# A change to a kernel

A Trainium2 kernel in raw Bass. Each change is traced through the code before it is run; then its result is given, and at the end why.

## The inputs

From the reference program:

~~~python
kernel_name = 'mk_recurrent_d1_jaxref_r8_ce7b84'
~~~

The reference program's inputs, by name, type and shape:

~~~text
L0_attn_x: float32 [8, 512, 128]
L0_attn_A: float32 [64, 64]
L0_attn_dt_A: float32 []
L0_attn_B_w: float32 [64, 128]
L0_attn_B_b: float32 [64]
L0_attn_C_w: float32 [64, 128]
L0_attn_C_b: float32 [64]
L0_attn_D_w: float32 [128, 64]
L0_attn_D_b: float32 [128]
L0_attn_conv_w: float32 [128, 1, 3]
L0_attn_conv_b: float32 [128]
L0_attn_gate_w: float32 [256, 128]
L0_attn_gate_b: float32 [256]
L0_attn_ln_in_g: float32 [128]
L0_attn_ln_in_b: float32 [128]
L0_attn_ln_st_g: float32 [64]
L0_attn_ln_st_b: float32 [64]
L0_ffn_ln_gamma: float32 [128]
L0_ffn_ln_beta: float32 [128]
L0_ffn_abel_w: float32 [128, 128]
L0_ffn_abel_b: float32 [128]
L0_ffn_moe_gate_w: float32 [128, 8]
L0_ffn_moe_gate_b: float32 [8]
L0_ffn_ew1: float32 [8, 128, 256]
L0_ffn_eb1: float32 [8, 256]
L0_ffn_ew2: float32 [8, 256, 128]
L0_ffn_eb2: float32 [8, 128]
L0_ffn_gens: float32 [3, 128, 128]
L0_ffn_gc_w: float32 [256, 1]
L0_ffn_gc_b: float32 [1]
~~~

## The kernel

This version passes the check below. Parts that the changes do not touch are left out, as marked.

~~~python
from contextlib import ExitStack
import concourse.bass as bass
from concourse import mybir
ALU = mybir.AluOpType
ACT = mybir.ActivationFunctionType
AX_X = mybir.AxisListType.X
F32 = mybir.dt.float32
BF16 = mybir.dt.bfloat16
F32R = mybir.dt.float32r
P = 128
EPS = 1e-5
SCALE_STEPS = 5
TAYLOR = 10
UNROLL = 8
SEG = 16
ROUNDS = 5
MAGIC_ROUNDS = 2
TOLERANCE = 1e-5
ROOT_TOLERANCE = 4e-3
ds = bass.ds
ROOT_SCALE = 0.375 ** 0.5
ROOT_MAGIC = float(0x5F3759DF - 3051435)
ROOT_LINEAR = -1.25 / ROOT_SCALE
ROOT_CONST = 1.875
def build(nc, I, out):
    NB, T, H = I["L0_attn_x"].shape
    S = I["L0_attn_A"].shape[0]
    E, _, F = I["L0_ffn_ew1"].shape
    NROT = I["L0_ffn_gens"].shape[0]
    K = F // P
    SUB = T // P
    NS = NB * SUB
    L = T // SEG
    assert NB * SEG == P and L % UNROLL == 0 and S == 64
    assert H == P and T % P == 0 and F % P == 0 and NROT + 1 == 4 and SUB == 4 and E == 8
    with ExitStack() as ctx:
        sems = {}
        def sem(name):
            if name not in sems:
                sems[name] = ctx.enter_context(nc.semaphore(name))
            return sems[name]
        def sb(name, shape, dt=F32):
            return ctx.enter_context(nc.sbuf_tensor(name, shape, dt))
        banks = [ctx.enter_context(nc.psum_tensor(f"bank{i}", [P, 512], F32)) for i in range(8)]
        ident = sb("ident", [P, P])
        ones = sb("ones", [P, P])
        shift = sb("shift", [P, P])
        shift2 = sb("shift2", [P, P])
        first_col = sb("first_col", [P, 1])
        center = sb("center", [S, S])
        iota_i = sb("iota_i", [P, NS * E], mybir.dt.int32)
        rank = sb("rank", [P, NS, E])
        eps_col = sb("eps_col", [P, 1])
        junk_col = sb("junk_col", [P, 1])
        cols = sb("cols", [P, 24])
        names = ["ln_in_g", "ln_in_b", "conv_b", "gate_b_in", "ln_gamma", "ln_beta", "B_b", "ln_st_g", "ln_st_b"]
        col = {n: cols[:, i:i + 1] for i, n in enumerate(names)}
        conv_w = cols[:, 10:13]
        conv_w1 = cols[:, 13:14]
        dt_col = cols[0:S, 14:15]
        row_mean = cols[:, 18:19]
        row_mean_b = cols[:, 19:20]
        half_gc_b = cols[:, 20:21]
        half_gate_b = cols[:, 21:22]
        C_b_col = cols[:, 15:16]
        eb1_col = sb("eb1_col", [P, E, K])
        eb1_rows = sb("eb1_rows", [E * K, P])
        rows = sb("rows", [1, 2 * P + E + 2])
        gc_w_row = rows[:, 0:2 * P]
        mgb_row = rows[:, 2 * P:2 * P + E]
        gc_b_row = rows[:, 2 * P + E:2 * P + E + 1]
        dt_row = rows[:, 2 * P + E + 1:2 * P + E + 2]
        bias_in = sb("bias_in", [3, 3, P])
        bias_rest = sb("bias_rest", [3, 2, 3, P])
        bias_part = sb("bias_part", [3, 2, 3, P], BF16)
        bias_mix = sb("bias_mix", [3, 3, P])
        bias_low = sb("bias_low", [3, 3, P])
        bias3 = sb("bias3", [3, 3, SUB, P], BF16)
        abel_b3, D_b3, gate_b3 = (bias3[:, i].rearrange("a s h -> a (s h)") for i in range(3))
        ones3 = sb("ones3", [3, P], BF16)
        bcast = sb("bcast", [P, 2 * P + E + 1])
        gc_w_all = bcast[:, 0:2 * P]
        mgb_all = bcast[:, 2 * P:2 * P + E]
        bias_src = sb("bias_src", [S, 2, P])
        bias_all = sb("bias_all", [P, 3, S])
        gate_w = sb("gate_w", [P, 2, P])
        gate_wT = sb("gate_wT", [P, 2, P])
        BC_w = sb("BC_w", [S, 2, P])
        B_wT = sb("B_wT", [P, S])
        C_wT = sb("C_wT", [P, 2, S])
        D_w = sb("D_w", [P, 2, S])
        D_wT = sb("D_wT", [P, 2, P])
        abel_in = sb("abel_in", [P, P])
        abel_w = [sb(name, [P, P], F32R)[:, :] for name in ("abel_high", "abel_rest")]
        router_w = sb("router_w", [P, E])
        ew1 = [sb(name, [P, E, F], F32R)[:, :, :] for name in ("ew1_high", "ew1_rest")]
        ew2 = sb("ew2", [P, E, K, P])
        eb2 = sb("eb2", [E, P])
        eb2T = sb("eb2T", [P, E])
        eb2r = sb("eb2r", [E, P])
        Mx = sb("Mx", [S, S])
        pick = sb("pick", [S, 2, P])
        Mrep = sb("Mrep", [P, 2, S])
        AbC = sb("AbC", [S, S])
        R23 = sb("R23", [P, P])
        Rall = sb("Rall", [P, P])
        X = sb("X", [P, NS, P])
        st = sb("st", [P, NS, 6])
        lnv = sb("lnv", [P, 8, NS])
        xpad = sb("xpad", [P, L + 2, P])
        xaT = sb("xaT", [P, NB, T])
        xf = sb("xf", [P, 2, NB, T], F32R)
        gi_all = sb("gi", [P, NB + 1, T])
        gi = gi_all[:, 1:, :]
        Dv = sb("Dv", [P, L, S])
        late = sb("late", [P, 2 * L * S])
        Wst = late[:, 0:L * S].rearrange("p (k n) -> p k n", n=S)
        csT = late[:, L * S:2 * L * S].rearrange("p (k n) -> p k n", n=P)
        CT = xaT[:, :, 0:2 * P].rearrange("p b (m n) -> p b m n", n=P)
        Rho = sb("Rho", [P, L + 1])
        hT = sb("hT", [P, 2, K, T])
        pulled = sb("pulled", [P, SUB, P])
        wdT_all = late[0:E, :].rearrange("e (q p) -> e q p", p=P)
        ew1_in = late[:, L * S:2 * L * S].rearrange("p (e f) -> p e f", e=E)
        ew2T = late[:, 0:E * F].rearrange("p (e k f) -> p e k f", e=E, k=K)
        ex = hT[:, :, :, :].rearrange("p a b c -> p (a b c)")
        XE, XT, EX, ET = (ex[:, i * 512:(i + 1) * 512].rearrange("p (m n) -> p m n", m=4) for i in range(4))
        pulled_cols = pulled[:, :, :].rearrange("p s h -> p (s h)")
        gens = pulled_cols[:, 0:NROT * P].rearrange("p (m n) -> p m n", m=NROT)
        A_in = pulled_cols[0:S, NROT * P:NROT * P + S]
        fx = xpad[:, :, :].rearrange("p a b -> p (a b)")[:, 0:4096]
        def buf(i):
            return fx[:, i * 512:(i + 1) * 512].rearrange("p (s h) -> p s h", s=SUB)
        abel, gate_t, silu_t, acc, diff, base, sc0, sc1 = (buf(i) for i in range(8))
        scaled = [sc0, sc1]
        dots = sb("dots", [P, 4, SUB])
        dot_a, dot_d, gc, gg = (dots[:, i] for i in range(4))
        zbuf = sb("zbuf", [P, 2, SUB, P])
        N_W = 19
        ident4 = ident[:, :].unsqueeze(1).broadcast_to([P, 4, P])
        mean, var, r1, nm1, rz, nmz, tmp, tmp2 = (lnv[:, i, :] for i in range(8))
        scratch = sb("scratch", [P, T])
        lg, oh1 = (scratch[:, i * NS * E:(i + 1) * NS * E].rearrange("p (q e) -> p q e", e=E) for i in range(2))
        oh2 = sb("oh2", [P, NS, E])
        wd = sb("wd", [P, NS, E])
        top = sb("top", [P, 7, NS])
        m1, m2, r_1, r_2, tw, w1, w2 = (top[:, i, :] for i in range(7))
        conv_order = list(range(1, NB)) + [0]
        group_order = [1, 2, 3, 0]
        def per_expert(ap):
            return ap.unsqueeze(2).broadcast_to([P, NS, E])
        def split_product(pe, o, a, b, start=True, stop=True):
            pe.matmul(o, a[0], b[0], start=start, stop=False)
            pe.matmul(o, a[0], b[1], start=False, stop=False)
            return pe.matmul(o, a[1], b[0], start=False, stop=stop)
        def conv_tile(n):
            return xaT[:, n, :].rearrange("p (k n) -> p k n", k=SUB)
        with nc.Block() as front:
            @front.sync
            def _(sp):
                def load(dst, src, name="weights_loaded"):
                    sp.dma_start(dst, src).then_inc(sem(name), 16)
                def as_col(name):
                    return I[name].rearrange("(p a) -> p a", a=1)
                load(gens, I["L0_ffn_gens"].rearrange("m p n -> p m n"), "expm_loaded")
                load(A_in, I["L0_attn_A"], "expm_loaded")
                load(dt_row, I["L0_attn_dt_A"], "expm_loaded")
                load(gate_w[:, :, :], I["L0_attn_gate_w"].rearrange("(j p) h -> p j h", p=P), "matrices_loaded")
                load(BC_w[:, 0, :], I["L0_attn_B_w"], "matrices_loaded")
                load(BC_w[:, 1, :], I["L0_attn_C_w"], "matrices_loaded")
                load(D_w[:, 0, :], I["L0_attn_D_w"], "matrices_loaded")
                load(D_w[:, 1, :], I["L0_attn_D_w"], "matrices_loaded")
                load(ew2[:, :, :, :], I["L0_ffn_ew2"].rearrange("e (k p) d -> p e k d", p=P), "ew2_loaded")
                load(col["ln_in_g"], as_col("L0_attn_ln_in_g"))
                load(col["ln_in_b"], as_col("L0_attn_ln_in_b"))
                load(col["conv_b"], as_col("L0_attn_conv_b"))
                load(conv_w, I["L0_attn_conv_w"].rearrange("h a k -> h (a k)"))
                load(col["gate_b_in"], I["L0_attn_gate_b"][P:2 * P].rearrange("(p a) -> p a", a=1))
                load(col["ln_gamma"], as_col("L0_ffn_ln_gamma"))
                load(col["ln_beta"], as_col("L0_ffn_ln_beta"))
                load(col["B_b"][0:S], as_col("L0_attn_B_b"))
                for half in (slice(0, S), slice(S, P)):
                    load(col["ln_st_g"][half], as_col("L0_attn_ln_st_g"))
                    load(col["ln_st_b"][half], as_col("L0_attn_ln_st_b"))
                    load(C_b_col[half], as_col("L0_attn_C_b"))
                load(eb2[:, :], I["L0_ffn_eb2"])
                load(eb1_rows[:, :], I["L0_ffn_eb1"].rearrange("e (k p) -> (e k) p", p=P))
                load(gc_w_row, I["L0_ffn_gc_w"].rearrange("p a -> a p"))
                load(mgb_row, I["L0_ffn_moe_gate_b"].rearrange("(a p) -> a p", a=1))
                load(gc_b_row, I["L0_ffn_gc_b"].rearrange("(a p) -> a p", a=1))
                for i in range(3):
                    load(bias_in[i:i + 1, 0, :], I["L0_ffn_abel_b"].rearrange("(a p) -> a p", a=1), "biases_loaded")
                    load(bias_in[i:i + 1, 1, :], I["L0_attn_D_b"].rearrange("(a p) -> a p", a=1), "biases_loaded")
                    load(bias_in[i:i + 1, 2, :], I["L0_attn_gate_b"][0:P].rearrange("(a p) -> a p", a=1), "biases_loaded")
                load(abel_in[:, :], I["L0_ffn_abel_w"], "small_loaded")
                load(router_w[:, :], I["L0_ffn_moe_gate_w"], "small_loaded")
                load(ew1_in[:, :, :], I["L0_ffn_ew1"].rearrange("e d f -> d e f"), "ew1_loaded")
            @front.gpsimd
            def _(pool):
                pool.memset(ident[:, :], 0.0).then_inc(sem("ident_zero"), 1)
                pool.wait_ge(sem("ident_zero"), 1)
                pool.affine_select(out=ident[:, :], in_=ident[:, :], compare_op=ALU.not_equal, fill=1.0, base=0,
                                   pattern=[[-1, P]], channel_multiplier=1).then_inc(sem("ident_ready"), 1)
                pool.memset(ones[:, :], 1.0).then_inc(sem("ones_ready"), 1)
                pool.memset(XE[:, 3, :], 0.0).then_inc(sem("expm_zero"), 1)
                pool.memset(XT[:, 3, :], 0.0).then_inc(sem("expm_zero"), 1)
                pool.memset(eps_col[:, :], EPS).then_inc(sem("eps_ready"), 1)
                pool.memset(shift[:, :], 0.0).then_inc(sem("shift_zero"), 1)
                pool.wait_ge(sem("shift_zero"), 1)
                pool.affine_select(out=shift[:, :], in_=shift[:, :], compare_op=ALU.not_equal, fill=1.0, base=1,
                                   pattern=[[-1, P]], channel_multiplier=1).then_inc(sem("shift_ones"), 1)
                pool.wait_ge(sem("shift_ones"), 1)
                pool.memset(shift[:, 0:P:SEG], 0.0)
                pool.memset(shift2[:, :], 0.0).then_inc(sem("shift2_zero"), 1)
                pool.wait_ge(sem("shift2_zero"), 1)
                pool.affine_select(out=shift2[:, :], in_=shift2[:, :], compare_op=ALU.not_equal, fill=1.0, base=2,
                                   pattern=[[-1, P]], channel_multiplier=1).then_inc(sem("shift2_ones"), 1)
                pool.wait_ge(sem("shift2_ones"), 1)
# ... lines 219 to 224 left out
                def split(high, low, value):
                    pool.tensor_copy(high, value).then_inc(sem("split_high"), 1)
                    parts.append(high)
                    pool.wait_ge(sem("split_high"), len(parts))
                    pool.tensor_tensor(low, value, high.bitcast(F32), ALU.subtract).then_inc(sem("split"), 1)
                def split_tile(n):
                    pool.wait_ge(sem("zT_used"), n + 1)
                    split(xf[:, 0, n, :], xf[:, 1, n, :], gi[:, n, :])
# ... lines 233 to 236 left out
                def bias_step(ins):
                    bias_steps.append(ins)
                    ins.then_inc(sem("bias_parts"), 1)
                    pool.wait_ge(sem("bias_parts"), len(bias_steps))
                def own(i, shape):
                    return ident[0:3, i:i + 1].unsqueeze(2).broadcast_to([3] + shape)
# ... lines 243 to 274 left out
                def z_transposes(n):
                    pe.wait_ge(sem("z_ready"), n + 1)
                    if n >= 2:
                        pe.wait_ge(sem("zT_used"), n - 1)
                    for s in range(SUB):
                        t = pe.transpose(banks[7 * (n % 2)][:, s * P:(s + 1) * P], zbuf[:, n % 2, s, :], ident[:, :])
                    t.then_inc(sem("zT"), 1)
                def ew2_transposes(q):
                    if q == 0:
                        pe.wait_ge(sem("ew2_loaded"), 16)
                    for i in range(4):
                        t = pe.transpose(banks[3 + q][:, i * P:(i + 1) * P], ew2[:, 2 * q + i // K, i % K, :], ident[:, :])
                    t.then_inc(sem("ew2_T"), 1)
                def gate_in(i):
                    pe.wait_ge(sem("conv"), i + 1)
                    if i < 2:
                        pe.wait_ge(sem("ew2T_copied"), i + 1)
                    else:
                        pe.wait_ge(sem("gate_read"), i - 1)
                    pe.matmul(banks[3 + i % 2][:, :], gate_wT[:, 1, :], xaT[:, conv_order[i], :], start=True, stop=True).then_inc(sem("gate_in"), 1)
                def tokens_product(bank, src, w, i, name):
                    g = group_order[i]
                    for k in range(8):
                        x = src[:, 2 * g + k // 4, (k % 4) * P:(k % 4 + 1) * P]
                        t = pe.matmul(banks[bank][:, k * S:(k + 1) * S], x, w, start=True, stop=True)
                    t.then_inc(sem(name), 1)
                def B_product(i):
                    pe.wait_ge(sem("gated"), min(2 * i + 3, NB))
                    if i >= 2:
                        pe.wait_ge(sem("B_copied"), i - 1)
                    elif i == 0:
                        pe.wait_ge(sem("ew2T_copied"), 3)
                        pe.wait_ge(sem("B_centred"), 1)
                    tokens_product(5 * (1 - i % 2), gi, B_wT[:, :], i, "B_proj")
                def ew2_rotation(q):
                    if q >= 2:
                        pe.wait_ge(sem("ew2r_ready"), q - 1)
                    for i in range(4 * q, 4 * q + 4):
                        t = pe.matmul(banks[1 + q % 2][:, (i % 4) * P:(i % 4 + 1) * P], ew2T[:, i // K, i % K, :], Rall[:, :], start=True, stop=True)
                    t.then_inc(sem("ew2_rotated"), 1)
                def router(n):
                    if n == 0:
                        pe.wait_ge(sem("small_loaded"), 32)
                        pe.wait_ge(sem("ew2T_copied"), 4)
                    pe.wait_ge(sem("zT_used"), n + 1)
                    for q in range(n * SUB, (n + 1) * SUB):
                        x = gi[:, n, (q % SUB) * P:(q % SUB + 1) * P]
                        t = pe.matmul(banks[6][:, q * E:(q + 1) * E], x, router_w[:, :], start=True, stop=True)
                    t.then_inc(sem("router"), 1)
# ... lines 324 to 425 left out
                def ew2_copy(q):
                    act.wait_ge(sem("ew2_T"), q + 1)
                    act.copy(ew2T[:, 2 * q:2 * q + 2, :, :], banks[3 + q][:, :].rearrange("p (e k f) -> p e k f", e=2, k=K)).then_inc(sem("ew2T_copied"), 1)
                def affine(n):
                    act.wait_ge(sem("zT"), n + 1)
                    z = banks[7 * (n % 2)][:, :]
                    act.activation(xpad[:, n * SUB + 1:(n + 1) * SUB + 1, :], z.rearrange("p (k n) -> p k n", k=SUB), ACT.Identity,
                                   bias=col["ln_in_b"], scale=col["ln_in_g"]).then_inc(sem("affine"), 1)
                    act.activation(gi[:, n, :], z, ACT.Identity, bias=col["ln_beta"], scale=col["ln_gamma"]).then_inc(sem("zT_used"), 1)
                def conv_centre(i):
                    n = conv_order[i]
                    act.wait_ge(sem("affine"), n + 1)
                    act.activation(conv_tile(n), xpad[:, n * SUB + 1:(n + 1) * SUB + 1, :], ACT.Identity, bias=col["conv_b"], scale=conv_w1)\
                       .then_inc(sem("conv_centre"), 1)
                def gate(i):
                    act.wait_ge(sem("router"), conv_order[i] + 1)
                    act.wait_ge(sem("split"), conv_order[i] + 2)
                    act.wait_ge(sem("gate_in"), i + 1)
                    act.activation(gi[:, conv_order[i], :], banks[3 + i % 2][:, :], ACT.Tanh, scale=0.5, bias=half_gate_b).then_inc(sem("gate_read"), 1)
                def rotated_copy(q):
                    act.wait_ge(sem("ew2_rotated"), q + 1)
                    act.copy(ew2[:, 2 * q:2 * q + 2, :, :], banks[1 + q % 2][:, :].rearrange("p (e k f) -> p e k f", e=2, k=K))\
                       .then_inc(sem("ew2r_ready"), 1)
# ... lines 449 to 518 left out
                def step(ins, name):
                    steps[name] += 1
                    ins.then_inc(sem(name), 1)
                    dve.wait_ge(sem(name), steps[name])
                def stats(n):
                    if n % 2 == 0:
                        dve.wait_ge(sem("x_loaded"), 64)
                    for s in range(SUB):
                        t = dve.bn_stats(st[:, n * SUB + s, :], X[:, n * SUB + s, :])
                    t.then_inc(sem("stats"), 1)
                def z_tile(n):
                    if n >= 2:
                        dve.wait_ge(sem("zT"), n - 1)
                    for s in range(SUB):
                        q = n * SUB + s
                        t = dve.tensor_scalar(zbuf[:, n % 2, s, :], X[:, q, :], rz[:, q:q + 1], nmz[:, q:q + 1], ALU.mult, ALU.add)
                    t.then_inc(sem("z_ready"), 1)
# ... lines 536 to 554 left out
                def gated(i):
                    n = conv_order[i]
                    dve.wait_ge(sem("gate_read"), i + 1)
                    dve.scalar_tensor_tensor(out=gi[:, n, :], in0=gi[:, n, :], scalar=1.0, in1=xaT[:, n, :], op0=ALU.add, op1=ALU.mult).then_inc(sem("gated"), 1)
                def B_copy(i):
                    g = group_order[i]
                    dve.wait_ge(sem("B_proj"), i + 1)
                    dve.tensor_tensor(Dv[:, g * 8:g * 8 + 8, :], banks[5 * (1 - i % 2)][:, :].rearrange("p (k n) -> p k n", n=S),
                                      bias_all[:, 2, :].unsqueeze(1).broadcast_to([P, 8, S]), ALU.add).then_inc(sem("B_copied"), 1)
# ... lines 564 to 662 left out
                def largest(logits, m, r, onehot):
                    step(dve.tensor_reduce(m, logits, AX_X, ALU.max), "routing_step")
                    step(dve.tensor_tensor(onehot, logits, per_expert(m), ALU.is_equal), "routing_step")
                    step(dve.tensor_tensor(onehot, onehot, rank[:, :, :], ALU.mult), "routing_step")
                    step(dve.tensor_reduce(r, onehot, AX_X, ALU.max), "routing_step")
                    step(dve.tensor_tensor(onehot, rank[:, :, :], per_expert(r), ALU.is_equal), "routing_step")
                dve.wait_ge(sem("router"), NB)
                dve.wait_ge(sem("rank_ready"), 1)
                step(dve.tensor_tensor(lg, banks[6][:, 0:NS * E].rearrange("p (s e) -> p s e", s=NS),
                                       mgb_all.unsqueeze(1).broadcast_to([P, NS, E]), ALU.add), "routing_step")
                B_copy(0)
                largest(lg, m1, r_1, oh1)
                B_copy(1)
                step(dve.scalar_tensor_tensor(out=wd[:, :, :], in0=oh1, scalar=-3e38, in1=lg, op0=ALU.mult, op1=ALU.add), "routing_step")
                largest(wd[:, :, :], m2, r_2, oh2[:, :, :])
                dve.tensor_tensor(w1, m1, m2, ALU.subtract).then_inc(sem("margin"), 1)
                B_copy(2)
                B_copy(3)
                dve.wait_ge(sem("margin_tanh"), 1)
                dve.tensor_scalar(w1, tw, 0.5, 0.5, ALU.mult, ALU.add)
                step(dve.tensor_scalar(w2, tw, -0.5, 0.5, ALU.mult, ALU.add), "routing_step")
                dve.tensor_tensor(oh1, oh1, per_expert(w1), ALU.mult)
                step(dve.tensor_tensor(oh2[:, :, :], oh2[:, :, :], per_expert(w2), ALU.mult), "routing_step")
                dve.tensor_tensor(wd[:, :, :], oh1, oh2[:, :, :], ALU.add).then_inc(sem("weights"), 1)
                dve.wait_ge(sem("B_copied"), 4)
                dve.wait_ge(sem("first_bias"), 1)
                dve.tensor_tensor(Dv[:, 0, :], Dv[:, 0, :], bias_all[:, 1, :], ALU.subtract)
        STEPS = ROUNDS * L
        TILE_STEPS = STEPS // NB
        HALVES = 4 * E
        assert STEPS == NB * TILE_STEPS and TILE_STEPS >= 18
        ring = sb("ring", [P, UNROLL, S])
        rs = sb("rs", [P, UNROLL])
        wT = sb("wT", [P, S])
        roots = sb("roots", [P, 4])
        q_now, y_now, z_now, w_now = (roots[:, i:i + 1] for i in range(4))
        guess = sb("guess", [P, 2, L + 1])
        guess_scale, guess_eps = guess[:, 0], guess[:, 1]
        z_all = sb("z_all", [P, L + 1])
        sqj = sb("sqj", [P, S])
        sqk = sb("sqk", [P, S])
        ends = sb("ends", [P, S])
        starts = sb("starts", [P, 5, S])
        start_now, new_old, kept_old, secant_x, secant_y = (starts[:, i] for i in range(5))
        secant = sb("secant", [P, 5])
        x_square, x_inverse, x_dot, x_offset, x_factor = (secant[:, i:i + 1] for i in range(5))
        gaps = sb("gaps", [P, S + L])
        below = sb("below", [P, S + L])
        close = sb("close", [P, 1])
        close1 = sb("close1", [1, 1])
        agreed = sb("agreed", [1, 1], mybir.dt.int32)
        HALF = UNROLL // 2
        PER = L + 1
        BASE = ROUNDS * PER
        psY, psS, psF = banks[0][:, 0:S], banks[0][:, S:3 * S], banks[0][0:1, 3 * S:3 * S + P]
        psN, psN2, psK = banks[0][:, S:2 * S], banks[0][:, 2 * S:3 * S], banks[0][:, 5 * S:6 * S]
        I32 = mybir.dt.int32
        def state(r, k):
            return Wst[:, k, :] if r == ROUNDS - 1 else ring[:, k % UNROLL, :]
        def cubic(dve, out, z, y, name, count):
            dve.scalar_tensor_tensor(out=w_now, in0=z, scalar=ROOT_LINEAR, in1=z, op0=ALU.add, op1=ALU.mult).then_inc(sem("root_w"), 1)
            dve.wait_ge(sem("root_w"), count)
            dve.scalar_tensor_tensor(out=out, in0=w_now, scalar=ROOT_CONST, in1=y, op0=ALU.add, op1=ALU.mult).then_inc(sem(name), 1)
        def square(dve, q, prev):
            return dve.tensor_tensor_reduce(sqj[:, :], prev, prev, ROOT_SCALE / S, ROOT_SCALE * EPS, ALU.mult, ALU.add, q)
        def first_guess(dve, count):
            dve.tensor_scalar(y_now.bitcast(I32), q_now.bitcast(I32), -0.5, ROOT_MAGIC, ALU.mult, ALU.add).then_inc(sem("root_y"), 1)
            dve.wait_ge(sem("root_y"), count)
            dve.scalar_tensor_tensor(out=z_now, in0=y_now, scalar=y_now, in1=q_now, op0=ALU.mult, op1=ALU.mult).then_inc(sem("root_z"), 1)
            dve.wait_ge(sem("root_z"), count)
        def root(dve, r, k, prev):
            turn = r * L + k
            rho = Rho[:, k:k + 1]
            if r < MAGIC_ROUNDS:
                square(dve, q_now, prev).then_inc(sem("norm"), 1)
                dve.wait_ge(sem("norm"), turn)
                first_guess(dve, turn)
                cubic(dve, rho, z_now, y_now, "root", turn)
            else:
                z = z_all[:, k:k + 1]
                dve.tensor_tensor_reduce(sqj[:, :], prev, prev, guess_scale[:, k:k + 1], guess_eps[:, k:k + 1], ALU.mult, ALU.add, z)\
                   .then_inc(sem("norm"), 1)
                dve.wait_ge(sem("norm"), turn)
                cubic(dve, rho, z, rho, "root", turn)
        def vector_step(dve, r, k):
            turn = r * PER + k + 1
            prev = state(r, k - 1) if k else start_now
            dve.wait_ge(sem("state"), turn)
            dve.transpose(wT[:, :], prev).then_inc(sem("state_T"), 1)
            if k == 0:
                if r == ROUNDS - 1:
                    dve.wait_ge(sem("expert_bias"), 2 * NB // 2)
                dve.wait_ge(sem("product"), turn)
                dve.tensor_tensor(state(r, 0), psY, Dv[:, 0, :], ALU.add).then_inc(sem("state"), 1)
                return
            root(dve, r, k, prev)
            dve.wait_ge(sem("root"), r * L + k)
            dve.wait_ge(sem("product"), turn)
            dve.scalar_tensor_tensor(out=state(r, k), in0=psY, scalar=Rho[:, k:k + 1], in1=Dv[:, k, :],
                                     op0=ALU.mult, op1=ALU.add).then_inc(sem("state"), 1)
        def vector_boundary(dve, r):
            turn = (r + 1) * PER
            last = state(r, L - 1)
            dve.wait_ge(sem("state"), turn)
            root(dve, r, L, last)
            dve.wait_ge(sem("root"), (r + 1) * L)
            dve.tensor_scalar(ends[:, :], last, Rho[:, L:L + 1], None, ALU.mult).then_inc(sem("state_T"), 1)
            if MAGIC_ROUNDS - 1 <= r < ROUNDS - 1:
                dve.scalar_tensor_tensor(out=guess_scale[:, 1:], in0=Rho[:, 1:], scalar=ROOT_SCALE / S, in1=Rho[:, 1:], op0=ALU.mult, op1=ALU.mult)
                dve.scalar_tensor_tensor(out=guess_eps[:, 1:], in0=Rho[:, 1:], scalar=ROOT_SCALE * EPS, in1=Rho[:, 1:], op0=ALU.mult, op1=ALU.mult)\
                   .then_inc(sem("guess"), 1)
            dve.wait_ge(sem("product"), turn)
            if r < 2:
                dve.tensor_copy(kept_old if r == 0 else secant_y, psN2)
                if r == 1:
                    dve.tensor_copy(new_old, psN)
                dve.tensor_copy(start_now, psN).then_inc(sem("state"), 1)
            elif r < ROUNDS - 1:
                dve.wait_ge(sem("secant"), 7 * (r - 2) + 5)
                dve.tensor_tensor_reduce(sqk[:, :], secant_x, psN2, x_inverse, x_offset, ALU.mult, ALU.add, x_factor).then_inc(sem("secant"), 1)
                dve.tensor_tensor(secant_y, psN, new_old, ALU.subtract).then_inc(sem("secant"), 1)
                dve.wait_ge(sem("secant"), 7 * (r - 2) + 7)
                if r == 2:
                    dve.tensor_copy(new_old, psN)
                dve.wait_ge(sem("secant"), 7 * (r - 2) + 6)
                dve.scalar_tensor_tensor(out=start_now, in0=secant_y, scalar=x_factor, in1=psN, op0=ALU.mult, op1=ALU.add).then_inc(sem("state"), 1)
            else:
                dve.tensor_tensor(gaps[:, 0:S], psN, start_now, ALU.subtract).then_inc(sem("gap"), 1)
            if MAGIC_ROUNDS - 1 <= r < ROUNDS - 1:
                dve.wait_ge(sem("guess"), r - MAGIC_ROUNDS + 2)
        def secant_part(dve, r, k):
            if r not in (2, 3):
                return
            if k == 1 and r == 3:
                dve.tensor_copy(secant_y, psK).then_inc(sem("kept"), 1)
            elif k == 2:
                if r == 3:
                    dve.wait_ge(sem("kept"), 1)
                dve.tensor_tensor(secant_x, secant_y, kept_old, ALU.subtract).then_inc(sem("secant"), 1)
            elif k == 3:
                dve.wait_ge(sem("secant"), 7 * (r - 2) + 1)
                dve.tensor_tensor_reduce(sqk[:, :], secant_x, secant_x, 1.0, 1e-30, ALU.mult, ALU.add, x_square).then_inc(sem("secant"), 1)
            elif k == 4:
                dve.wait_ge(sem("secant"), 7 * (r - 2) + 2)
                dve.reciprocal(x_inverse, x_square).then_inc(sem("secant"), 1)
            elif k == 5:
                dve.tensor_tensor_reduce(sqk[:, :], secant_x, secant_y, 1.0, 0.0, ALU.mult, ALU.add, x_dot).then_inc(sem("secant"), 1)
            elif k == 6:
                dve.wait_ge(sem("secant"), 7 * (r - 2) + 4)
                dve.wait_ge(sem("secant"), 7 * (r - 2) + 3)
                dve.scalar_tensor_tensor(out=x_offset, in0=x_dot, scalar=-1.0, in1=x_inverse, op0=ALU.mult, op1=ALU.mult).then_inc(sem("secant"), 1)
            elif k == 7 and r == 2:
                dve.tensor_copy(kept_old, secant_y).then_inc(sem("kept_moved"), 1)
        def vector_check(dve):
            dve.tensor_scalar(gaps[:, S:S + L], z_all[:, 1:L + 1], TOLERANCE / ROOT_TOLERANCE / ROOT_SCALE, -TOLERANCE / ROOT_TOLERANCE, ALU.mult, ALU.add)\
               .then_inc(sem("gap"), 1)
            dve.memset(ends[:, :], 0.0).then_inc(sem("cleared"), 1)
            dve.wait_ge(sem("gap"), 2)
            dve.tensor_scalar(below[:, :], gaps[:, :], TOLERANCE, None, ALU.is_le).then_inc(sem("check"), 1)
            dve.wait_ge(sem("check"), 1)
            dve.scalar_tensor_tensor(out=gaps[:, :], in0=gaps[:, :], scalar=-TOLERANCE, in1=below[:, :], op0=ALU.is_ge, op1=ALU.mult).then_inc(sem("check"), 1)
            dve.wait_ge(sem("check"), 2)
            dve.tensor_reduce(close[:, 0:1], gaps[:, :], AX_X, ALU.min).then_inc(sem("close_col"), 1)
            dve.wait_ge(sem("close_row"), 1)
            dve.tensor_reduce(close1[:, 0:1], psF, AX_X, ALU.min).then_inc(sem("check"), 1)
            dve.wait_ge(sem("check"), 3)
            dve.tensor_copy(agreed[:, :], close1[:, 0:1]).then_inc(sem("agreed"), 1)
        def tensor_step(pe, turn):
            pe.wait_ge(sem("state_T"), turn)
            pe.sem_inc(sem("tick"), 1)
            for c in range(2):
                for a in range(4):
                    q = slice(32 * a, 32 * a + 32)
                    t = pe.matmul(psY[q], wT[q, 32 * c:32 * c + 32], Mrep[q, c, :], start=(c == 0), stop=(c == 1))
            t.then_inc(sem("product"), 1)
        def tensor_boundary(pe, turn):
            pe.wait_ge(sem("state_T"), turn)
            pe.matmul(psN, shift[:, :], ends[:, :], start=True, stop=True)
            pe.matmul(psN2, shift2[:, :], ends[:, :], start=True, stop=True).then_inc(sem("product"), 1)
        def vector_round(dve, r):
            def step(turn, count, prev, u, d):
                dve.wait_ge(sem("state"), turn)
                dve.transpose(wT[:, :], prev).then_inc(sem("state_T"), 1)
                exact_root(count, prev, rs[:, u:u + 1])
                dve.wait_ge(sem("product"), turn)
                dve.scalar_tensor_tensor(out=ring[:, u, :], in0=psY, scalar=rs[:, u:u + 1], in1=d, op0=ALU.mult, op1=ALU.add)\
                   .then_inc(sem("state"), 1)
            def exact_root(count, prev, out):
                square(dve, q_now, prev).then_inc(sem("exact"), 1)
                dve.wait_ge(sem("exact"), 8 * count - 7)
                dve.tensor_scalar(y_now.bitcast(I32), q_now.bitcast(I32), -0.5, ROOT_MAGIC, ALU.mult, ALU.add).then_inc(sem("exact"), 1)
                dve.wait_ge(sem("exact"), 8 * count - 6)
                dve.scalar_tensor_tensor(out=z_now, in0=y_now, scalar=y_now, in1=q_now, op0=ALU.mult, op1=ALU.mult).then_inc(sem("exact"), 1)
                dve.wait_ge(sem("exact"), 8 * count - 5)
                dve.scalar_tensor_tensor(out=w_now, in0=z_now, scalar=ROOT_LINEAR, in1=z_now, op0=ALU.add, op1=ALU.mult).then_inc(sem("exact"), 1)
                dve.wait_ge(sem("exact"), 8 * count - 4)
                dve.scalar_tensor_tensor(out=x_dot, in0=w_now, scalar=ROOT_CONST, in1=y_now, op0=ALU.add, op1=ALU.mult).then_inc(sem("exact"), 1)
                dve.wait_ge(sem("exact"), 8 * count - 3)
                dve.scalar_tensor_tensor(out=z_now, in0=x_dot, scalar=x_dot, in1=q_now, op0=ALU.mult, op1=ALU.mult).then_inc(sem("exact"), 1)
                dve.wait_ge(sem("exact"), 8 * count - 2)
                dve.scalar_tensor_tensor(out=w_now, in0=z_now, scalar=ROOT_LINEAR, in1=z_now, op0=ALU.add, op1=ALU.mult).then_inc(sem("exact"), 1)
                dve.wait_ge(sem("exact"), 8 * count - 1)
                dve.scalar_tensor_tensor(out=out, in0=w_now, scalar=ROOT_CONST, in1=x_dot, op0=ALU.add, op1=ALU.mult).then_inc(sem("exact"), 1)
                dve.wait_ge(sem("exact"), 8 * count - 0)
            at = BASE + r * PER
            dve.wait_ge(sem("cleared"), 1)
            dve.tensor_copy(ring[:, UNROLL - 1, :], ends[:, :]).then_inc(sem("state"), 1)
            dve.wait_ge(sem("state"), at + 1)
            dve.transpose(wT[:, :], ring[:, UNROLL - 1, :]).then_inc(sem("state_T"), 1)
            dve.memset(rs[:, 0:1], 1.0)
            dve.wait_ge(sem("stored"), r * (2 * L // HALF) + 2)
            dve.wait_ge(sem("product"), at + 1)
            dve.tensor_tensor(ring[:, 0, :], psY, Dv[:, 0, :], ALU.add).then_inc(sem("state"), 1)
            for k in range(1, UNROLL):
                if k == HALF:
                    dve.wait_ge(sem("stored"), r * (2 * L // HALF) + 4)
                step(at + k + 1, r * L + k, ring[:, k - 1, :], k, Dv[:, k, :])
            with dve.Fori(1, L // UNROLL) as j:
                for u in range(UNROLL):
                    if u % HALF == 0:
                        dve.wait_ge(sem("stored"), r * (2 * L // HALF) + j * 4 + 2 * (u // HALF) + 2)
                    dve.tensor_copy(ends[:, :], Dv[:, ds(j * UNROLL + u, 1), :].squeeze(1)).then_inc(sem("d_copied"), 1)
                    dve.wait_ge(sem("d_copied"), r * (L - UNROLL) + (j - 1) * UNROLL + u + 1)
                    step(at + j * UNROLL + u + 1, r * L + j * UNROLL + u, ring[:, (u - 1) % UNROLL, :], u, ends[:, :])
            last = ring[:, UNROLL - 1, :]
            dve.wait_ge(sem("state"), at + PER)
            exact_root((r + 1) * L, last, Rho[:, L:L + 1])
            dve.tensor_scalar(ends[:, :], last, Rho[:, L:L + 1], None, ALU.mult).then_inc(sem("state_T"), 1)
            dve.wait_ge(sem("product"), at + PER)
            dve.wait_ge(sem("stored"), (r + 1) * (2 * L // HALF) + 2)
            dve.tensor_copy(ends[:, :], psN).then_inc(sem("new_start"), 1)
            dve.wait_ge(sem("new_start"), r + 1)
        def tensor_round(pe, r):
            with pe.Fori(0, L // UNROLL) as j:
                for u in range(UNROLL):
                    tensor_step(pe, BASE + r * PER + j * UNROLL + u + 1)
            tensor_boundary(pe, BASE + r * PER + PER)
        def pool_round(pool, r):
            with pool.Fori(0, L // UNROLL) as j:
                for h in range(2):
                    at = j * UNROLL + h * HALF
                    part = slice(h * HALF, (h + 1) * HALF)
                    pool.wait_ge(sem("state"), BASE + r * PER + j * UNROLL + (h + 1) * HALF + 1)
                    pool.tensor_copy(Wst[:, ds(at, HALF), :], ring[:, part, :]).then_inc(sem("stored"), 1)
                    pool.tensor_copy(Rho[:, ds(at, HALF)], rs[:, part]).then_inc(sem("stored"), 1)
        def fallback(eng, one_round):
            eng.wait_ge(sem("agreed"), 1)
            settled = eng.value_load(agreed[0:1, 0:1], min_val=0, max_val=1)
            with eng.If(settled < 1):
                with eng.Fori(0, SEG) as r:
                    one_round(eng, r)
            eng.end_ifs()
        gc_w_sum = gate_w[:, 0]
        junk = scratch[:, 0:2 * P].rearrange("p (a h) -> p a h", a=2)
        factor = gi_all[:, :, :].rearrange("p b (s h) -> p (b s) h", s=SUB)
        bH = banks[1:5]
        bE = banks[5:7]
        bR = banks[7]
        bR4 = bR[:, :].rearrange("p (s h) -> p s h", s=SUB)
        def vector_dot(dve, x, w, o, s, name):
            dve.tensor_tensor_reduce(junk[:, s % 2, :], x[:, s, :], w, 1.0, 0.0, ALU.mult, ALU.add, o[:, s:s + 1]).then_inc(sem(name), 1)
        def vector_mix(dve, n, s):
            if s == 0:
                dve.wait_ge(sem("difference"), n + 1)
            if s in (2, 3):
                dve.wait_ge(sem("dot_moe"), n * SUB + s - 1)
            if s < SUB:
                vector_dot(dve, diff, gc_w_all[:, P:2 * P], dot_d, s, "dot_moe")
            else:
                dve.wait_ge(sem("dot_moe"), (n + 1) * SUB)
                dve.wait_ge(sem("dot_abel"), (n + 1) * SUB)
                dve.tensor_tensor(gc, dot_a, dot_d, ALU.add).then_inc(sem("mix_dot"), 1)
        def scalar_mix(act, n, part):
            if part == 0:
                act.wait_ge(sem("mix_dot"), n + 1)
                act.activation(gg, gc, ACT.Tanh, scale=0.5, bias=half_gc_b).then_inc(sem("mix_tanh"), 1)
                act.wait_ge(sem("mix_tanh"), n + 1)
                act.activation(gg, gg, ACT.Copy, scale=0.5, bias=0.5).then_inc(sem("mix_gate"), 1)
                act.wait_ge(sem("mix_gate"), n + 1)
                for s in range(SUB):
                    t = act.activation(pulled[:, s, :], diff[:, s, :], ACT.Copy, scale=gg[:, s:s + 1])
                t.then_inc(sem("pulled"), 1)
            else:
                act.wait_ge(sem("ffn"), n + 1)
                act.activation(silu_t, base, ACT.Tanh, scale=0.5).then_inc(sem("silu_tanh"), 1)
        def pool_mix(pool, n, part):
            if part == 0:
                pool.wait_ge(sem("pulled"), n + 1)
                pool.wait_ge(sem("base"), n + 1)
                pool.tensor_tensor(base, base, pulled[:, :, :], ALU.add).then_inc(sem("ffn"), 1)
            elif part == 1:
                pool.wait_ge(sem("silu_tanh"), n + 1)
                pool.tensor_tensor(silu_t, silu_t, base, ALU.mult).then_inc(sem("silu_product"), 1)
            elif part == 2:
                pool.wait_ge(sem("silu_product"), n + 1)
                pool.tensor_tensor(base, silu_t, base, ALU.add).then_inc(sem("silu"), 1)
            elif part == 3:
                pool.wait_ge(sem("silu"), n + 1)
                pool.wait_ge(sem("gate"), n + 1)
                pool.tensor_tensor(gate_t, gate_t, base, ALU.mult).then_inc(sem("gate_product"), 1)
            else:
                pool.wait_ge(sem("gate_product"), n + 1)
                pool.tensor_tensor(factor[:, ds(n * SUB, SUB), :], gate_t, base, ALU.add).then_inc(sem("mixed"), 1)
        with nc.Block() as block:
            @block.tensor
            def _(pe):
                def layer1(n, e, k):
                    if k == 0:
                        pe.wait_ge(sem("hidden"), n * E + e + 1)
                    x_tile = [xf[:, a, n, :] for a in range(2)]
                    t = split_product(pe, bH[(e % 2) * 2 + k][:, :], [w[:, e, k * P:(k + 1) * P] for w in ew1], x_tile)
                    if k == K - 1:
                        t.then_inc(sem("pre_hidden"), 1)
                def layer2(n, e, h):
                    if h == 0:
                        pe.wait_ge(sem("hidden"), n * E + e + 3)
                        pe.wait_ge(sem("scaled"), n * E + e + 1)
                    for s in range(h * SUB // 2, (h + 1) * SUB // 2):
                        for k in range(K):
                            t = pe.matmul(bE[e % 2][:, s * P:(s + 1) * P], hT[:, e % 2, k, s * P:(s + 1) * P], ew2[:, e, k, :],
                                          start=(k == 0), stop=(k == K - 1))
                    if h == 1:
                        t.then_inc(sem("expert_out"), 1)
                def experts_bias(n, subtiles):
                    if subtiles[0] == 0:
                        pe.wait_ge(sem("CT_copied"), n + 1)
                    for s in subtiles:
                        t = pe.matmul(bR[:, s * P:(s + 1) * P], wdT_all[:, n * SUB + s, :], eb2r[:, :], start=True, stop=True)
                    t.then_inc(sem("expert_bias"), 1)
                def abel_pre(n, subtiles):
                    if subtiles[0] == 0:
                        pe.wait_ge(sem("sum_started"), n + 1)
                        pe.matmul(bR[:, :], ones3[:, :], abel_b3, start=True, stop=False)
                    for s in subtiles:
                        t = split_product(pe, bR[:, s * P:(s + 1) * P], [xf[:, a, n, s * P:(s + 1) * P] for a in range(2)], abel_w, False, s == SUB - 1)
                    t.then_inc(sem("abel_pre"), 1)
                def gate_pre(n):
                    pe.wait_ge(sem("abel"), n + 1)
                    pe.matmul(bR[:, :], ones3[:, :], gate_b3, start=True, stop=False)
                    for s in range(SUB):
                        t = pe.matmul(bR[:, s * P:(s + 1) * P], xaT[:, n, s * P:(s + 1) * P], gate_wT[:, 0, :], start=False, stop=(s == SUB - 1))
                    t.then_inc(sem("gate_pre"), 1)
                def C_proj(n):
                    pe.wait_ge(sem("gate"), n + 2)
                    pe.matmul(bR[:, :], C_wT[:, :, :].rearrange("p a n -> p (a n)"), xaT[:, n, :], start=True, stop=True).then_inc(sem("C_proj"), 1)
                def expert_half(n, h):
                    g, m = divmod(h - 2, 4)
                    if h < 2:
                        layer1(n, 0, h)
                    elif m >= 2:
                        layer2(n, g, m - 2)
                    elif g < E - 1:
                        layer1(n, g + 1, m)
                    else:
                        layer2(n, E - 1, m)
                for r in range(ROUNDS):
                    for k in range(L):
                        if r == 3 and k == 1:
                            pe.wait_ge(sem("state_T"), r * PER + k + 1)
                            pe.matmul(psK, shift[:, :], start_now, start=True, stop=True)
                        tensor_step(pe, r * PER + k + 1)
                        n, i = divmod(r * L + k, TILE_STEPS)
                        for h in range(-(-i * HALVES // TILE_STEPS), -(-(i + 1) * HALVES // TILE_STEPS)):
                            expert_half(n, h)
                        if i in (1, 3):
                            experts_bias(n, (i - 1, i))
                        if i in (9, 10):
                            abel_pre(n, (2 * i - 18, 2 * i - 17))
                        if i == 17:
                            gate_pre(n)
                        if i == 19:
                            C_proj(n)
                    tensor_boundary(pe, (r + 1) * PER)
                pe.wait_ge(sem("close_col"), 1)
                pe.transpose(psF, close[:, 0:1], ident[:, :]).then_inc(sem("close_row"), 1)
                fallback(pe, tensor_round)
            @block.scalar
            def _(act):
                act.sem_inc(sem("hidden"), 2)
                act.sem_inc(sem("scaled"), 2)
                act.sem_inc(sem("gate"), 1)
                act.sem_inc(sem("CT_copied"), 1)
                act.activation(junk_col[:, :], eps_col[:, :], ACT.Gelu)
                with act.Fori(0, NB) as n:
                    def gelus(e):
                        act.wait_ge(sem("pre_hidden"), n * E + e + 1)
                        if e >= 2:
                            act.wait_ge(sem("expert_out"), n * E + e - 1)
                        else:
                            act.wait_ge(sem("expert_out_seen"), n * E + e + 1)
                        for k in range(K):
                            t = act.activation(hT[:, e % 2, k, :], bH[(e % 2) * 2 + k][:, :], ACT.Gelu, bias=eb1_col[:, e, k:k + 1])
                        t.then_inc(sem("hidden"), 1)
                    def scale(e):
                        act.wait_ge(sem("expert_out"), n * E + e + 1)
                        act.wait_ge(sem("added"), n * E + e + 1)
                        for s in range(SUB):
                            w = wd[:, ds(n * SUB + s, 1), e:e + 1].squeeze(1)
                            t = act.activation(scaled[e % 2][:, s, :], bE[e % 2][:, s * P:(s + 1) * P], ACT.Copy, scale=w)
                        t.then_inc(sem("scaled"), 1)
                        act.sem_inc(sem("expert_out_seen"), 1)
                    gelus(0)
                    gelus(1)
                    scale(0)
                    act.wait_ge(sem("expert_bias"), 2 * (n + 1))
                    act.wait_ge(sem("difference"), n + 1)
                    act.copy(acc, bR4).then_inc(sem("sum_started"), 1)
                    gelus(2)
                    scale(1)
                    gelus(3)
                    scale(2)
                    gelus(4)
                    scalar_mix(act, n, 0)
                    act.wait_ge(sem("abel_pre"), 2 * (n + 1))
                    act.wait_ge(sem("dot_abel"), (n + 1) * SUB)
                    act.wait_ge(sem("base"), n + 1)
                    act.activation(abel, bR4, ACT.Gelu).then_inc(sem("abel"), 1)
                    scale(3)
                    gelus(5)
                    scale(4)
                    scalar_mix(act, n, 1)
                    gelus(6)
# ... lines 1085 to 1104 left out
            def _(dve):
                dve.sem_inc(sem("dot_abel"), SUB)
                dve.tensor_tensor(gc_w_sum, gc_w_all[:, 0:P], gc_w_all[:, P:2 * P], ALU.add).then_inc(sem("gc_sum"), 1)
                dve.wait_ge(sem("gc_sum"), 1)
                dve.memset(start_now[:, :], 0.0).then_inc(sem("state"), 1)
                for r in range(ROUNDS):
                    for k in range(L):
# ... lines 1112 to 1132 left out
                    def add(e):
                        pool.wait_ge(sem("scaled"), n * E + e + 3)
                        if e == 0:
                            pool.wait_ge(sem("sum_started"), n + 1)
                        else:
                            pool.wait_ge(sem("added"), n * E + e + 2)
                        pool.tensor_tensor(acc, acc, scaled[e % 2], ALU.add).then_inc(sem("added"), 1)
# ... lines 1140 to 1184 left out
            def _(pool):
                for n in range(0, NB, 2):
                    pool.wait_ge(sem("gated_ssm"), n + 1)
                    pool.tensor_tensor(outb[:, n], outb[:, n], X[:, n * SUB:(n + 1) * SUB, :], ALU.add).then_inc(sem("even_rows"), 1)
# ... lines 1189 to 1205 left out
            def _(act):
                for g in range(4):
                    act.wait_ge(sem("cs_T"), g + 1)
                    act.activation(csT[:, g * 4:g * 4 + 4, :], banks[g][:, :].rearrange("p (k n) -> p k n", k=4), ACT.Identity,
                                   scale=col["ln_st_g"], bias=col["ln_st_b"]).then_inc(sem("state_affine"), 1)
            @block.sync
            def _(sp):
                rows_out = out.rearrange("b (q k) h -> (b q) k h", k=L)
                for n in range(NB):
                    sp.wait_ge(sem("odd_rows" if n % 2 else "even_rows"), n // 2 + 1)
                    sp.dma_start(rows_out[:, n * SUB:(n + 1) * SUB, :], outb[:, n]).then_inc(sem("out_stored"), 16)
                sp.wait_ge(sem("out_stored"), 16 * NB)
_INS = ["L0_attn_x", "L0_attn_A", "L0_attn_dt_A", "L0_attn_B_w", "L0_attn_B_b", "L0_attn_C_w", "L0_attn_C_b", "L0_attn_D_w",
# ... lines 1219 to 1222 left out
def kernel(**inputs):
# ... lines 1224 to 1228 left out
    arrays, I = {}, {}
    for name in _INS:
# ... lines 1231 to 1234 left out
        I[name] = nc.dram_tensor(f"in_{name}", a.shape, _mybir.dt.from_np(a.dtype), kind="ExternalInput").ap()
    out = nc.dram_tensor("out_0", inputs["L0_attn_x"].shape, _mybir.dt.float32, kind="ExternalOutput").ap()
# ... lines 1237 to 1240 left out
~~~

## The check

Each version is built for the chip and then run in the instruction-level simulator with its race detector on. The run must end, and the outputs must be finite and agree with the reference within bounds. A version can fail by a data race, a semaphore race, a deadlock, NaN or inf, wrong values, a read of memory that it has not written, or a refusal by the build. The simulator fills memory that was never written with NaN and refuses most reads of bytes that still belong to an earlier tile.

## Change 1, to the kernel above

~~~diff
--- before.py
+++ after.py
@@ -15,7 +15,7 @@
 SEG = 16
 ROUNDS = 5
 MAGIC_ROUNDS = 2
-TOLERANCE = 1e-5
+TOLERANCE = 1e-12
 ROOT_TOLERANCE = 4e-3
 ds = bass.ds
 ROOT_SCALE = 0.375 ** 0.5
@@ -866,6 +866,7 @@
                 dve.wait_ge(sem("exact"), 8 * count - 0)
             at = BASE + r * PER
             dve.wait_ge(sem("cleared"), 1)
+            dve.wait_ge(sem("state"), at)
             dve.tensor_copy(ring[:, UNROLL - 1, :], ends[:, :]).then_inc(sem("state"), 1)
             dve.wait_ge(sem("state"), at + 1)
             dve.transpose(wT[:, :], ring[:, UNROLL - 1, :]).then_inc(sem("state_T"), 1)
@@ -881,6 +882,7 @@
                 for u in range(UNROLL):
                     if u % HALF == 0:
                         dve.wait_ge(sem("stored"), r * (2 * L // HALF) + j * 4 + 2 * (u // HALF) + 2)
+                    dve.wait_ge(sem("state"), at + j * UNROLL + u + 1)
                     dve.tensor_copy(ends[:, :], Dv[:, ds(j * UNROLL + u, 1), :].squeeze(1)).then_inc(sem("d_copied"), 1)
                     dve.wait_ge(sem("d_copied"), r * (L - UNROLL) + (j - 1) * UNROLL + u + 1)
                     step(at + j * UNROLL + u + 1, r * L + j * UNROLL + u, ring[:, (u - 1) % UNROLL, :], u, ends[:, :])
~~~

### Trace

1. Hunks.
   - Hunk 1 sets `TOLERANCE` from 1e-5 to 1e-12. It feeds `vector_check` (`gaps`, `below`, `close`, `agreed`).
   - Hunk 2 adds `wait_ge(sem("state"), at)` before the copy of `ends` into `ring[:, 7]` in `vector_round`.
   - Hunk 3 adds `wait_ge(sem("state"), at + j * UNROLL + u + 1)` before the dynamic `Dv` copy into `ends`.
   - There is no new buffer or operand.

2. Sizes: NB*16 = 128 gives NB = 8. SUB = 4 gives T = 512, L = 32, PER = 33, BASE = 165.

3. What does the tolerance do? The root part becomes (z/ROOT_SCALE - 1)*2.5e-10 against 1e-12, so it still means 4e-3. The state part asks |psN - start_now| <= 1e-12 in fp32, which secant rounds will hardly give outside exact zeros. So `agreed` should be 0 and `If(settled < 1)` runs 16 rounds of the fallback. The question becomes whether the fallback is correct.

4. Can hunk 2 hang? `state` gets 1 from the `start_now` memset, 32 per main round, and 1 per boundary for r = 0..3. That is 1 + 160 + 4 = 165. At r = 0, `at` = 165, which is met. The ring copy makes 166 = at+1, and the steps k = 0..31 reach at+33 = 198, the next `at`. At r = 15, `at` = 660 and the end is 693. The wait is always reachable.

5. Can hunk 3 hang? Before step 8j+u the count is at+1+8j+u. For j=1,u=0 it needs at+9, reached by k=7. For j=2,u=3 it needs at+20, reached by k=18. For j=3,u=7 it needs at+32, reached by k=30. Each asks exactly for the previous step. It closes the rewrite of `ends` while the previous `scalar_tensor_tensor` still reads it as `in1`.

6. `state_T` and `product`: each is 33 per main round, so 165 at entry. Fallback transposes make at+1..at+32 and the `ends` scaling makes at+33. `tensor_step` waits BASE+33r+8j+u+1, and `tensor_boundary` waits at+33. They match. `wT` is rewritten only after `product` of the earlier step. `psY` is rewritten only after a transpose that itself followed the `state` of its reader.

7. `exact`: eight increments per root, 32 roots per round (k = 1..31 and the final one with count (r+1)*32). The first increment of root `count` makes 8*count-7. Each dependent operation is preceded by a wait for its producer, so the Trainium skill's warning on same-engine reads after writes is met. `d_copied` is 24 per round: r=0,j=1,u=0 gives 1, and j=3,u=7 gives 24. `new_start` gives r+1.

8. `stored`: pool adds 16 per round. DVE wants 16r+2 before `ring[:, 0]`, but pool first waits for `state` >= at+5. With no initial amount, r=0 would stop there. The initial increment could lie in left-out lines of the pool or other blocks. The formulas all fit an initial 2: k=4 wants 4, so the first half is stored, available at at+5. j=1,u=0 wants 6, so both halves are stored at at+9. j=1,u=4 wants 8, stored after at+13. The end wants 18. The seed is unseen and stays a residual risk.

9. Does pool race on `ring`, `rs`, `Wst` or `Rho`? It reads a half only after `state` covers its last step, and DVE overwrites that half only after the `stored` waits above. `memset(rs[:, 0:1])` of the next round follows the wait for 16(r+1)+2. Pool's `Wst` writes come after at+5, when all main-round reads are finished. `Rho[:, L:L+1]` is DVE's own column, while pool writes 0..31.

10. `ends`: `memset` is covered by `cleared`, and the memset itself follows the round-4 `product` wait, so PE has finished reading. Later, `psN` is copied to `ends` after `product` at+33. The next ring copy follows `new_start`. `ring[:, 7]` is overwritten after its pool read by `stored`. Bank 0 accesses alternate between PE and DVE by semaphores, including `psF`, where PE continues only after `agreed`.

11. Values: starts are zero, and each round passes the normalised ends to the next segment through `shift`. Sixteen rounds fill SEG = 16 segments exactly. Two cubic corrections take a few-percent guess to fp32 accuracy. k=0 adds `psY` unscaled, as the main path does. Final `Wst` and `Rho` have the same meaning.

12. Weighing: the riskiest access is the rewrite of `ends` inside the dynamic loop, closed by the hunk 3 wait. Remaining doubts are the unseen seed of `stored` and the unseen callers. The forecast is that the forced fallback runs cleanly and the version passes.

Verdict before the run: it passes the check (chance of passing: 82 in 100).

### Result

The version passed the check.

## Why change 1 passed

A near version failed with a data race:

~~~text
RaceCondition: Single-core race (core 0)
WRITE(ends) without proper synchronization with prior op READ(ends) which is DVE instruction #1544, but this WRITE is only synchronized with DVE instructions through #1543.
Prior Instruction I-7019 : DVE TensorScalarPtr wait:S[product]>=R[DVE_tmp_6980] out=[dt.float32@ring_set:[[512, 128], [1, 64]]] in=[dt.float32@bank0_set:[[512, 128], [1, 64]], dt.float32@rs_set:[[8, 128], [1, 1]], dt.float32@ends_set:[[64, 128], [1, 64]]] op0=AluOpType.mult reverse0=False op1=AluOpType.add reverse1=False apply_transpose=False is_tensor_scalar_addr=False is_scalar_tensor_tensor=True is_tensor_tensor_scan=False negate_second_output=False  update:S[state]++1
[cut]
~~~

From that version to this one:

~~~diff
--- before.py
+++ after.py
@@ -867,4 +867,5 @@
             at = BASE + r * PER
             dve.wait_ge(sem("cleared"), 1)
+            dve.wait_ge(sem("state"), at)
             dve.tensor_copy(ring[:, UNROLL - 1, :], ends[:, :]).then_inc(sem("state"), 1)
             dve.wait_ge(sem("state"), at + 1)
@@ -882,4 +883,5 @@
                     if u % HALF == 0:
                         dve.wait_ge(sem("stored"), r * (2 * L // HALF) + j * 4 + 2 * (u // HALF) + 2)
+                    dve.wait_ge(sem("state"), at + j * UNROLL + u + 1)
                     dve.tensor_copy(ends[:, :], Dv[:, ds(j * UNROLL + u, 1), :].squeeze(1)).then_inc(sem("d_copied"), 1)
                     dve.wait_ge(sem("d_copied"), r * (L - UNROLL) + (j - 1) * UNROLL + u + 1)
~~~

The place most likely to break is the one-buffer reuse of `ends` in the `Fori` of `vector_round`. Each trip copies a `Dv` slice into `ends`, and `step` then reads it as `in1` of the `scalar_tensor_tensor` that increments `state`. The next trip overwrites `ends`.

In the near version nothing between those two made DVE wait for that read when `u % HALF` was not 0. The `d_copied` wait comes after the overwrite. The message names the read: `ends_set` with `bank0_set` and `rs_set`, `update:S[state]++1`. DVE was synchronized through #1543, while the read is #1544. The unnamed write is likely the `Dv` copy, since the later scaling of `ends` already waits for `at + PER`.

The line `dve.wait_ge(sem("state"), at + j * UNROLL + u + 1)` is met only by the previous step's increment: step k leaves `at + k + 2`, so k = 8 leaves at+10, the value asked at j = 1, u = 1. The deciding rule comes from the message: program order on DVE does not count as synchronization.

The other added wait, for `at`, repeats a wait already passed: 165 in `vector_boundary`, or `at + PER` of the previous round. The Trainium skill calls the Vector queue strict FIFO and reports stale reads after writes; it does not settle this write after read on a chip, which was not run.

The trace in hindsight. The forecast was right. Step 5 decided it: it found the wait for the previous step and said it closes the rewrite of `ends` while the earlier instruction still reads it. The counts recompute: 1 + 160 + 4 = 165 at entry, 693 after round 15, 24 `d_copied` per round.

Step 8 rested on left-out lines for an initial 2 in `stored`. The near run met a fallback instruction that reads `ends`, which lies behind the wait for `stored` >= 2, so a seed exists. That run also shows that the 1e-12 tolerance, which both versions have, led into the fallback, as step 3 expected.

To carry over. When a loop in raw Bass refills a single buffer, check that a wait or an explicit drain before the refill covers the instruction that last read it, even if both run on DVE; a wait on the refill's own semaphore that comes after the refill is too late.
